# A change to a kernel

A Trainium2 kernel in raw Bass. Each change is traced through the code before it is run; then its result is given, and at the end why.

## The inputs

From the reference program:

~~~python
kernel_name = 'mk_gnn_resnorm_d2_gnn_r8_0d7f06'
~~~

The reference program's inputs, by name, type and shape:

~~~text
x: float32 [12500, 128]
src: int32 [212500]
dst: int32 [212500]
edge_attr_128: float32 [212500, 128]
L0_gnn_WQ: float32 [128, 128]
L0_gnn_WK: float32 [128, 128]
L0_gnn_WV: float32 [128, 128]
L0_gnn_WE: float32 [128, 128]
L0_gnn_bn_gamma: float32 [128]
L0_gnn_bn_beta: float32 [128]
L1_gnn_W: float32 [128, 128]
L1_gnn_att_src: float32 [128]
L1_gnn_att_dst: float32 [128]
L1_gnn_bias_gat: float32 [128]
L1_gnn_W1: float32 [128, 128]
L1_gnn_b1: float32 [128]
L1_gnn_g1: float32 [128]
L1_gnn_be1: float32 [128]
L1_gnn_W2: float32 [128, 128]
L1_gnn_b2: float32 [128]
L1_gnn_g2: float32 [128]
L1_gnn_be2: float32 [128]
~~~

## The kernel

This version passes the check below. Parts that the changes do not touch are left out, as marked.

~~~python
from contextlib import ExitStack
import concourse.bass as bass
from concourse import mybir
F32 = mybir.dt.float32
I32 = mybir.dt.int32
ALU = mybir.AluOpType
ACT = mybir.ActivationFunctionType
AX = mybir.AxisListType.X
P = 128
D = 128
H = 8
DH = D // H
N = 12500
E = 212500
G = 512
NG = -(-N // G)
NP = NG * G
T = G // P
NB = NP // P
CE = 512
K = CE // P
U, V = 8, 16
B = 8
STAGES = 3
NC = -(-(-(-E // CE)) // V) * V
CR = 104
CJ = NC // CR
W = 64
# ... lines 29 to 39 left out
LEAD = 2
# ... lines 41 to 50 left out
    def __init__(self, eng, sem, start=0):
        self.eng, self.sem, self.start, self.n = eng, sem, start, 0
# ... lines 53 to 56 left out
def alone(eng, passed):
    eng.sem_inc(passed, 1)
def lead(eng, sems, by):
    for sem in sems:
        eng.sem_inc(sem, by)
# ... lines 62 to 75 left out
def exists(g):
    return not isinstance(g, int) or g < NG
# ... lines 78 to 98 left out
def window_base(nc, eng, m, c, j):
    base = eng.value_load(m["base_row"][0:1, bass.ds(c, 1)], min_val=0, max_val=N - 1)
    return nc.s_assert_within(base + j * W, 0, N - 1, skip_runtime_bounds_check_because="j*64 is at most the chunk's "
                              "largest destination less base[c]")
# ... lines 103 to 117 left out
def build(nc, xt, xk, src_cols, dst_rows, dst_cols, edges, weights, vectors, out):
    with ExitStack() as ctx:
        def sb(name, shape, dt=F32):
            return ctx.enter_context(nc.sbuf_tensor(name, shape, dt))
# ... lines 122 to 141 left out
        m["ident"] = sb("ident", [P, P])
# ... lines 143 to 145 left out
        m["passed"] = ctx.enter_context(nc.semaphore("passed"))
# ... lines 147 to 162 left out
def edges0(nc, m, xk, src_cols, dst_rows, dst_cols, edges, weights, vectors):
    with ExitStack() as ctx:
        sem = lambda name: counted(nc, ctx, m, name)
        sb = lambda name, shape, dt=F32: ctx.enter_context(nc.sbuf_tensor(name, shape, dt))
        ps = lambda name, shape: ctx.enter_context(nc.psum_tensor(name, shape, F32))
# ... lines 168 to 170 left out
        base_ready, base_stored, base_back = sem("base_ready"), sem("base_stored"), sem("base_back")
        ident_zero, made, step, scratch_free = sem("ident_zero"), sem("made"), sem("pro_step"), sem("scratch_free")
        projected, taken = sem("projected"), sem("taken")
        kv_stored = [sem(f"kv_stored{s}") for s in range(STAGES)]
        q_stored = [sem(f"q_stored{s}") for s in range(2)]
        rows = acc[0:CR, 0, 0:CJ * CE].rearrange("p (j e) -> p j e", e=CE)
        low = acc[0:CR, 0, CJ * CE:2 * CJ * CE].rearrange("p (j e) -> p j e", e=CE)
        rows_i = acc[0:CR, 0, 2 * CJ * CE:3 * CJ * CE].bitcast(I32).rearrange("p (j e) -> p j e", e=CE)
        cols_i = acc[:, 0, 3 * CJ * CE:3 * CJ * CE + NC * K].bitcast(I32).rearrange("p (c k) -> p c k", k=K)
        nodes_x = acc[:, 1, :].rearrange("p (g k q) -> p g k q", k=T, q=P)
        base_f = sb("base_f", [P, CJ])
        base_i = sb("base_i", [P, CJ], I32)
        far_f = sb("far_f", [P, CJ])
        far_i = sb("far_i", [P, CJ], I32)
        base_all_i = sb("base_all_i", [P, NC], I32)
        base_all = sb("base_all", [P, NC])
        far_row = sb("far_row", [P, NC + 1])
        kv_out = sb("kv_out", [P, STAGES, T, 2 * D])
        q_out = sb("q_out", [P, 2, T, D])
        kv_rows = m["kv_table"].rearrange("(g p k) d -> g p (k d)", k=T, p=P)
        q_rows = m["q_table"].rearrange("(g p k) d -> g p (k d)", k=T, p=P)
        src_in = [sem(f"src_in{i}") for i in range(2)]
        edge_in = [sem(f"edge_in{u}") for u in range(4)]
        window_in = [sem(f"window_in{u}") for u in range(4)]
        kv_in = m["rows_in"][0:U]
# ... lines 196 to 203 stand in the diff
        eat = sb("eat", [P, 4, CE])
        qw = sb("qw", [W, 4, D])
        local = sb("local", [W, 4, CE])
        line = sb("line", [P, 1])
        kv = sb("kv_g", [P, U, K, ROW0])
        hot = sb("hot", [P, 4, K, W])
        hott = sb("hott", [W, 2, CE])
        prod = sb("prod", [P, CE])
        score = sb("score", [P, 2, K * H])
        sums = sb("sums", [W, 2, D + H])
        ps_pair = ps("ps_pair", [P, 2, 2, CE])
        ps_eh = ps_pair[:, 0].rearrange("p b (k d) -> p b k d", d=D)
        ps_q = ps_pair[:, 1].rearrange("p b (k d) -> p b k d", d=D)
        ps_sum = ps("ps_sum", [P, 2, CE // 2])
        ps_turn = ps("ps_turn", [P, 2, CE])
        ps_iota = ps("ps_iota", [P, CE])[:, 0:W]
        regs = ctx.enter_context(ExitStack())
        block = ctx.enter_context(nc.Block())
        @block.sync
        def _(sp):
            sp.dma_start(rows_i, dst_rows.rearrange("(p j) e -> p j e", j=CJ)).then_inc(rows_in, 16)
            sp.dma_start(cols_i, dst_cols).then_inc(cols_in, 16)
            def load_src(first, i):
                sp.dma_start(idx[:, i], src_cols[:, bass.ds(first, B * K)]).then_inc(src_in[i], 16)
# ... lines 228 to 241 left out
                sp.wait_ge(taken, 2 * g + 2)
                sp.dma_start(kv_rows[g], kv_out[:, g % STAGES].rearrange("p k d -> p (k d)")).then_inc(kv_stored[g % STAGES], 16)
            sp.wait_ge(local_ready, 1)
            sp.dma_start(m["local_table"].rearrange("(p j) e -> p j e", j=CJ), low).then_inc(local_stored, 16)
            for g in range(6):
                store_kv(g)
            sp.wait_ge(base_stored, 32)
            sp.dma_start(m["base_row"][0:1, 0:NC], m["base_table"].unsqueeze(0)).then_inc(base_back, 16)
            sp.dma_start(m["base_row"][FAR_ROW:FAR_ROW + 1, 0:NC], m["far_table"].unsqueeze(0)).then_inc(base_back, 16)
            sp.dma_start(base_all_i[:], m["base_table"].partition_broadcast(P)).then_inc(base_back, 16)
            for g in range(6, NG):
                store_kv(g)
            sp.wait_ge(local_stored, 16)
            for u in range(4):
                load_local(u, u)
                load_edges(u, u)
            for g in range(NG):
                sp.wait_ge(taken, 2 * NG + g + 1)
                sp.dma_start(q_rows[g], q_out[:, g % 2].rearrange("p k d -> p (k d)")).then_inc(q_stored[g % 2], 16)
            sp.wait_ge(base_back, 48)
            for s in range(2):
                sp.wait_ge(q_stored[s], 16 * ((NG + 1 - s) // 2))
            load_bases(sp, m, bases[0:4], 0)
            for u in range(4):
                load_window(u, u)
# ... lines 267 to 273 stand in the diff
                    load_window(v, v)
                if v % B == 5 and not (peeled and c + 11 >= NC):
                    sp.wait_ge(kv_in[7], landed(c, v % U, 16 * K, U))
                    load_src((c - v) * K + (v // B + 2) * (B * K), v // B)
            over_chunks(sp, body, NC, V)
        @block.gpsimd
        def _(pool):
            nc.gpsimd.memset(m["ident"][:], 0.0).then_inc(ident_zero, 1)
            pool.wait_ge(ident_zero, 1)
            nc.gpsimd.affine_select(out=m["ident"][:], in_=m["ident"][:], compare_op=ALU.not_equal, fill=1.0,
                                    base=0, pattern=[[-1, P]], channel_multiplier=1).then_inc(made, 1)
            nc.gpsimd.iota(m["iota"][:], pattern=[[1, W]], base=0, channel_multiplier=0,
                           allow_small_or_imprecise_dtypes=True).then_inc(made, 1)
            nc.gpsimd.iota(m["shifts"][:], pattern=[[W, SHIFTS]], base=0, channel_multiplier=0,
                           allow_small_or_imprecise_dtypes=True).then_inc(made, 1)
            nc.gpsimd.memset(m["power"][:], -0.5).then_inc(made, 1)
            nc.gpsimd.iota(line[:], pattern=[[0, 1]], base=0, channel_multiplier=1,
                           allow_small_or_imprecise_dtypes=True).then_inc(made, 1)
            pool.wait_ge(scratch_free, 1)
            pool.wait_ge(local_stored, 16)
            nc.gpsimd.memset(acc[:, 0], 0.0).then_inc(clear, 1)
            def gather(c, v, last=False):
                u, i = v % U, v // B
                if u == 0:
                    pool.wait_ge(src_in[i], landed(c, v, 16, V))
                alone(pool, m["passed"])
                for k in range(-(-LAST // P) if last else K):
                    nc.gpsimd.indirect_dma_start(
                        out=kv[:, u, k, 0:2 * D], out_offset=None, in_=m["kv_table"],
                        in_offset=bass.IndirectOffsetOnAxis(ap=idx[:, i, u * K + k:u * K + k + 1],
                                                            axis=0)).then_inc(kv_in[u], 16)
            for s in range(STAGES):
                pool.wait_ge(kv_stored[s], 16 * (-(-(NG - s) // STAGES)))
            for u in range(U):
                gather(u, u)
            def body(c, v, peeled):
                pool.wait_ge(summed, c + 1 + LEAD)
                gather(c + U, (v + U) % V, peeled and c + U == NC - 1)
            over_chunks(pool, body, NC - U, V)
            pool.wait_ge(made, 5)
# ... lines 314 to 320 stand in the diff
                for piece, (first, end) in enumerate(XK_PIECES):
                    if g == first:
                        pe.wait_ge(xk_in[piece], 16)
                if g >= 2:
                    pe.wait_ge(taken, 2 * g - 2)
                for k in range(T):
                    mm = nc.tensor.matmul(ps_pair[:, g % 2, k // 2, at(k % 2, 2 * D)], nodes_x[:, g, k], wkv, start=True, stop=True)
                    if k % 2 == 1:
                        mm.then_inc(projected, 1)
            for g in range(NG):
                pe.wait_ge(taken, 2 * NG - 2 + g // 2 * 2 if g < 4 else 2 * NG + g - 3)
                for k in range(T):
                    mm = nc.tensor.matmul(ps_pair[:, 1 - g % 4 // 2, g % 2, at(k, D)], nodes_x[:, g, k], m["w"][:, WQ], start=True, stop=True)
                mm.then_inc(projected, 1)
            pe.wait_ge(made, 5)
            pe.wait_ge(taken, 3 * NG)
            def spread_out(c, u, first=False):
                b = u % 2
                pe.wait_ge(edge_in[u % 4], landed(c, u % 4, 16, 4))
                if not first:
                    pe.wait_ge(gated, c - 1 + LEAD)
                for k in range(K):
                    nc.tensor.matmul(ps_eh[:, b, k], eat[:, u % 4, at(k, P)], m["w"][:, WE], start=True, stop=True)
                pe.wait_ge(window_in[u % 4], landed(c, u % 4, 16, 4))
# ... lines 345 to 351 stand in the diff
                pe.wait_ge(valued, c + 1)
                pe.wait_ge(sums_out, c - 1 + LEAD)
                for k in range(K):
                    mm = nc.tensor.matmul(ps_sum[0:W, b, 0:D + H], hot[:, u % 4, k], kv[:, u, k, D:ROW0],
                                          start=(k == 0), stop=(k == K - 1))
                mm.then_inc(summed, 1)
            def turn_sums(c, u):
# ... lines 359 to 365 stand in the diff
            spread_out(0, 0, True)
            spread_out(1, 1, True)
            def body(c, u, peeled):
                sum_up(c, u)
                if not (peeled and c + 2 >= NC):
                    spread_out(c + 2, (u + 2) % U)
                turn_sums(c, u)
            over_chunks(pe, body, NC, U)
        @block.scalar
        def _(act):
            act.dma_start(m["w"][:], weights).then_inc(weights_in, 16)
            for piece, (first, end) in enumerate(XK_PIECES):
                act.dma_start(acc[:, 1, first * G:end * G], xk[:, first * G:end * G]).then_inc(xk_in[piece], 16)
            act.dma_start(m["vec"][:], vectors).then_inc(weights_in, 16)
            lead(act, [sums_out], LEAD)
            for g in range(NG):
                if g >= STAGES:
                    act.wait_ge(kv_stored[g % STAGES], 16 * (g // STAGES))
                for half in range(2):
                    act.wait_ge(projected, 2 * g + half + 1)
                    nc.scalar.activation(kv_out[:, g % STAGES, 2 * half:2 * half + 2].rearrange("p k d -> p (k d)"),
                                         ps_pair[:, g % 2, half], ACT.Identity).then_inc(taken, 1)
            for g in range(NG):
                if g >= 2:
                    act.wait_ge(q_stored[g % 2], 16 * (g // 2))
# ... lines 391 to 393 left out
            def keep_sums(c, u):
                b = u % 2
                act.wait_ge(summed, c + 1 + LEAD)
                act.wait_ge(turned, c - 1 + LEAD)
                nc.scalar.copy(sums[:, b], ps_sum[0:W, b, 0:D + H]).then_inc(sums_out, 1)
            def weigh(c, u):
                act.wait_ge(scored, c + 1)
# ... lines 401 to 409 left out
        def _(dve):
# ... lines 411 to 421 left out
            nc.vector.tensor_tensor(low, rows, base_f[0:CR, :].unsqueeze(2).to_broadcast([CR, CJ, CE]),
                                    ALU.subtract).then_inc(local_ready, 1)
            dve.wait_ge(cols_in, 16)
            do(nc.vector.tensor_copy(m["dst_local"][:], cols_i))
            dve.sem_inc(scratch_free, 1)
            dve.wait_ge(base_back, 48)
            do(nc.vector.tensor_copy(base_all[:], base_all_i[:]))
            do(nc.vector.tensor_tensor(m["dst_local"][:], m["dst_local"][:],
                                       base_all[:].unsqueeze(2).to_broadcast([P, NC, K]), ALU.subtract))
            reach = far_row[FAR_ROW:FAR_ROW + 1]
            do(nc.vector.tensor_copy(reach[:, 0:NC], m["base_row"][FAR_ROW:FAR_ROW + 1, 0:NC]))
            do(nc.vector.tensor_reduce(reach[:, NC:NC + 1], reach[:, 0:NC], AX, ALU.max))
            do(nc.vector.tensor_copy(m["base_row"][FAR_ROW:FAR_ROW + 1, NC:NC + 1], reach[:, NC:NC + 1]))
            dve.wait_ge(made, 5)
            do(nc.vector.memset(ps_turn[:, :, 0:2 * W], 0.0))
            do(nc.vector.tensor_copy(ps_iota, m["iota"][:]))
            lead(dve, [gated, added], LEAD)
            def one_hot(c, u):
                nc.vector.tensor_tensor(hot[:, u % 4],
                                        m["dst_local"][:, bass.ds(c, 1), :].rearrange("p a k -> p (a k)")
                                        .unsqueeze(2).to_broadcast([P, K, W]),
                                        ps_iota.unsqueeze(1).to_broadcast([P, K, W]),
                                        ALU.is_equal).then_inc(hot_ready, 1)
            def one_hot_turned(c, u):
                dve.wait_ge(local_in[u % 4], landed(c, u % 4, 16, 4))
                nc.vector.tensor_scalar(hott[:, u % 2], local[:, u % 4], line[0:W], None, ALU.is_equal).then_inc(hott_ready, 1)
            def attend(c, u):
# ... lines 449 to 455 stand in the diff
                dve.wait_ge(mult, c * 2 + 1)
                nc.vector.tensor_tensor(prod[:], prod[:], flat(ps_eh[:, b]), ALU.mult).then_inc(gated, 1)
                dve.wait_ge(gated, c + 1 + LEAD)
                nc.vector.tensor_reduce(score[:, b], prod[:].rearrange("p (h d) -> p h d", d=DH), AX,
                                        ALU.add).then_inc(mult, 1)
                dve.wait_ge(mult, c * 2 + 2)
                nc.vector.tensor_scalar(score[:, b], score[:, b], CLIP, -CLIP, ALU.min, ALU.max).then_inc(scored, 1)
            def value(c, u):
                dve.wait_ge(weighed, c + 1)
                values = kv[:, u, :, D:2 * D].rearrange("p k (h d) -> p k h d", d=DH)
                nc.vector.tensor_tensor(values, values, kv[:, u, :, 2 * D:ROW0].unsqueeze(3).to_broadcast([P, K, H, DH]),
                                        ALU.mult).then_inc(valued, 1)
            bases = base_registers(dve, regs, U, "dve0_base")
            def add_up(c, u):
                b = u % 2
                window = acc[:, 0:2, bass.ds(known_base(nc, dve, bases[u]), W)]
                dve.wait_ge(turned, c + 1 + LEAD)
                dve.wait_ge(added, c + LEAD)
                nc.vector.tensor_tensor(window, window, ps_turn[:, b, 0:2 * W].rearrange("p (a w) -> p a w", w=W),
                                        ALU.add).then_inc(added, 1)
            for c in range(3):
                one_hot(c, c)
            one_hot_turned(0, 0)
            one_hot_turned(1, 1)
# ... lines 480 to 497 left out
def far_windows0(nc, m, src_cols, edges):
    with ExitStack() as ctx:
        sem = lambda name: counted(nc, ctx, m, name)
        sb = lambda name, shape, dt=F32: ctx.enter_context(nc.sbuf_tensor(name, shape, dt))
        ps = lambda name, shape: ctx.enter_context(nc.psum_tensor(name, shape, F32))
        src_in, edge_in, kv_in = sem("far0_src_in"), sem("far0_edge_in"), sem("far0_kv_in")
        hot_ready, turned, copied = sem("far0_hot_ready"), sem("far0_turned"), sem("far0_copied")
        spread, scored, weighed = sem("far0_spread"), sem("far0_scored"), sem("far0_weighed")
        valued, summed, added, step = sem("far0_valued"), sem("far0_summed"), sem("far0_added"), sem("far0_step")
# ... lines 507 to 527 left out
        def _(pool):
            def body(c, j, visit):
                pool.wait_ge(src_in, visit * 16)
                alone(pool, m["passed"])
# ... lines 532 to 537 left out
        def _(pe):
            def body(c, j, visit):
                pe.wait_ge(edge_in, visit * 32)
                pe.wait_ge(hot_ready, visit)
                alone(pe, m["passed"])
                for k in range(K):
                    mm = nc.tensor.transpose(ps_hott[0:W, at(k, P)], hot[:, k], m["ident"][:])
                mm.then_inc(turned, 1)
                pe.wait_ge(copied, visit)
                alone(pe, m["passed"])
                for k in range(K):
                    nc.tensor.matmul(ps_q[:, k], hott[:, at(k, P)], qw[:], start=True, stop=True)
                for k in range(K):
                    mm = nc.tensor.matmul(ps_eh[:, k], eat[:, at(k, P)], m["w"][:, WE], start=True, stop=True)
                mm.then_inc(spread, 1)
                pe.wait_ge(valued, visit)
                alone(pe, m["passed"])
                for k in range(K):
                    nc.tensor.matmul(ps_sum[:, 0:W], kv[:, k, D:2 * D], hot[:, k], start=(k == 0), stop=(k == K - 1))
                for k in range(K):
                    mm = nc.tensor.matmul(ps_sum[0:H, W:2 * W], pex[:, k], hot[:, k], start=(k == 0), stop=(k == K - 1))
                mm.then_inc(summed, 1)
            over_far_windows(pe, m, body)
        @block.scalar
        def _(act):
            def body(c, j, visit):
                act.wait_ge(turned, visit)
                nc.scalar.copy(hott[:], ps_hott[0:W, :]).then_inc(copied, 1)
                act.wait_ge(scored, visit)
# ... lines 567 to 569 left out
        def _(dve):
            dve.sem_inc(step, 4)
            def body(c, j, visit):
                do = Steps(dve, step, visit * 4).ordered
                do(nc.vector.tensor_tensor(nodes[:], m["iota"][:], m["shifts"][:, bass.ds(j, 1)].to_broadcast([P, W]),
                                           ALU.add))
                nc.vector.tensor_tensor(hot[:], m["dst_local"][:, bass.ds(c, 1), :].rearrange("p a k -> p (a k)")
                                        .unsqueeze(2).to_broadcast([P, K, W]),
                                        nodes[:].unsqueeze(1).to_broadcast([P, K, W]),
                                        ALU.is_equal).then_inc(hot_ready, 1)
                dve.wait_ge(spread, visit)
# ... lines 581 to 584 left out
                nc.vector.tensor_scalar(score[:], score[:], CLIP, -CLIP, ALU.min, ALU.max).then_inc(scored, 1)
                dve.wait_ge(weighed, visit)
                values = kv[:, :, D:2 * D].rearrange("p k (h d) -> p k h d", d=DH)
                nc.vector.tensor_tensor(values, values, pex[:].unsqueeze(3).to_broadcast([P, K, H, DH]),
# ... lines 589 to 591 left out
                dve.wait_ge(summed, visit)
# ... lines 593 to 596 left out
def batch_norm_scale(nc, do, mv, rstd, scale, shift, gamma, beta):
    do(nc.vector.tensor_tensor(scale, rstd, gamma, ALU.mult))
    do(nc.vector.tensor_tensor(shift, mv[:, 0:1], scale, ALU.mult))
    return nc.vector.tensor_tensor(shift, beta, shift, ALU.subtract)
# ... lines 601 to 611 left out
def nodes0(nc, m, xt):
    with ExitStack() as ctx:
        done_with, m["used"] = m["used"], []
        sem = lambda name: counted(nc, ctx, m, name)
        sb = lambda name, shape, dt=F32: ctx.enter_context(nc.sbuf_tensor(name, shape, dt))
        ps = lambda name, shape: ctx.enter_context(nc.psum_tensor(name, shape, F32))
# ... lines 618 to 629 left out
        rate, both = m["rate"], m["both"]
        inv = sb("inv", [P, NB * H])
        stats = sb("bn_slices", [P, NG, 6])
        mv, scale, shift = sb("bn_mv", [P, 2]), sb("bn_scale", [P, 1]), sb("bn_shift", [P, 1])
# ... lines 634 to 681 left out
        def _(pe):
            nc.tensor.matmul(ps_wide[:, 0, 0:D], w[:, W1G], m["ident"][:], start=True, stop=True).then_inc(wt_turned, 1)
            def turn_den(piece):
                first, end = DEN_PIECES[piece]
                for i in range((end - first) * T):
                    mm = nc.tensor.matmul(ps_rows[:, piece, at(i, H)], acc[0:H, 1, at(first * T + i, P)],
                                          m["ident"][0:H, 0:H], start=True, stop=True)
                mm.then_inc(den_turned, 1)
            def spread_inv(g):
# ... lines 691 to 693 left out
                for k in range(T):
                    mm = nc.tensor.matmul(ps_wide[:, g % 2, at(k, P)], y[:, g % 4, at(k, P)], m["ident"][:], start=True, stop=True)
                mm.then_inc(inv_spread, 1)
# ... lines 697 to 712 left out
            def variance(g):
# ... lines 714 to 716 left out
                for k in range(T):
                    mm = nc.tensor.matmul(ps_small[:, g % 2, k:k + 1], sq[:, g % 2, at(k, P)], over_d[:], start=True, stop=True)
                mm.then_inc(var_made, 1)
            def multiply(g):
# ... lines 721 to 723 left out
                for k in range(T):
                    mm = nc.tensor.matmul(ps_xl[:, g % 2 * T + k, 0:ROW1], third[:, at(g * T + k, P)], waug[:],
                                          start=True, stop=True)
                mm.then_inc(rows_made, 1)
            centre(0)
            nc.tensor.matmul(ps_small[:, 0, 0:1], centre_w[:], shift[:], start=True, stop=True).then_inc(ct_made, 1)
# ... lines 730 to 739 left out
        def _(act):
            act.wait_ge(wt_turned, 1)
            nc.scalar.copy(w1gt[:], ps_wide[:, 0, 0:D]).then_inc(wt_copied, 1)
            for g in range(NG):
# ... lines 744 to 748 left out
                nc.scalar.copy(y[:, g % 4].rearrange("p (b d) -> p b d", d=DH),
                               inv[:, at(g, T * H)].unsqueeze(2).to_broadcast([P, T * H, DH])).then_inc(inv_wide, 1)
# ... lines 751 to 758 left out
        def _(dve):
            do = Steps(dve, h_step).ordered
            nc.vector.memset(over_d[:], 1.0 / D).then_inc(prepared, 1)
            nc.vector.tensor_scalar(centre_w[:], m["ident"][:], 1.0 / D, None, ALU.subtract).then_inc(prepared, 1)
# ... lines 763 to 805 left out
            def scale_rows(g):
# ... lines 807 to 809 left out
                    dve.wait_ge(row_out[g % 4], 16 * (g // 4))
                    dve.wait_ge(aside, g - 3)
                nc.vector.tensor_tensor(xl[:, g % 4], ps_xl[:, at(g % 2, T), 0:ROW1],
                                        rate[:, at(g, T)].unsqueeze(2).to_broadcast([P, T, ROW1]), ALU.mult).then_inc(scaled, 1)
            do(nc.vector.tensor_tensor(shift[:], mv[:, 0:1], scale[:], ALU.mult))
            nc.vector.tensor_tensor(shift[:], vec[:, BETA0:BETA0 + 1], shift[:], ALU.subtract).then_inc(shift_ready, 1)
            add_x(0)
            dve.wait_ge(ct_made, 1)
            nc.vector.tensor_copy(ct[:], ps_small[:, 0, 0:1]).then_inc(ct_ready, 1)
            add_x(1)
            add_x(2)
            for g in range(NG):
                add_eps(g)
                if exists(g + 3):
                    add_x(g + 3)
                if g >= 1:
                    scale_rows(g - 1)
            scale_rows(NG - 1)
def edges1(nc, m, src_cols):
    with ExitStack() as ctx:
        sem = lambda name: ctx.enter_context(nc.semaphore(name))
        sb = lambda name, shape, dt=F32: ctx.enter_context(nc.sbuf_tensor(name, shape, dt))
        ps = lambda name, shape: ctx.enter_context(nc.psum_tensor(name, shape, F32))
        src_in = [sem(f"src1_in{i}") for i in range(2)]
        ad_in = [sem(f"ad_in{u}") for u in range(U)]
# ... lines 835 to 842 stand in the diff
        self_step, self_ready, self_spread, self_kept = sem("self_step"), sem("self_ready"), sem("self_spread"), sem("self_kept")
        rate_spread, x1_ready, row_turned, row_kept = sem("rate_spread"), sem("x1_ready"), sem("row_turned"), sem("row_kept")
        x1_stored = [sem(f"x1_stored{b}") for b in range(NG // 5)]
        ones_set = sem("ones_set1")
        idx = sb("idx1", [P, 2, B * K], I32)
        adw = sb("adw", [P, U, W])
        xg = sb("xg", [P, V, K, ROW1])
        ones = m["w"][:, WQ]
        raw, off, pw = m["raw"], m["off"], m["pw"]
        top = sb("top", [P, 2, W])
        col = sb("col", [W, 2])
        newm = sb("newm", [P, 2, W])
        drop = sb("drop", [P, 2, W])
        pws = sb("pws", [P, 2, W])
        ps_lg = ps("ps_lg", [P, 4, G])
        lg, fade = ps_lg[:, :, 0:K * W].rearrange("p b (k w) -> p b k w", w=W), ps_lg[:, :, K * W:(K + 1) * W]
        ps_tops = ps("ps_tops", [P, 2, G])
        ps_top, ps_max = ps_tops[:, :, 0:P], ps_tops[:, :, P:P + W]
        ps_sum = ps("ps_sum1", [P, 2, CE // 2])
        ps_iota = ps("ps_iota1", [P, G])[:, 0:W]
        regs = ctx.enter_context(ExitStack())
        block = ctx.enter_context(nc.Block())
        acc, third = m["acc"], m["third"]
        rate, both, self_logit = m["rate"], m["both"], m["self_logit"]
        x1t = acc[:, 1].rearrange("p (g n) -> p g n", n=G)
        ad = off.rearrange("p k w -> p (k w)")[0:NB, 0:P]
        @block.sync
        def _(sp):
# ... lines 871 to 889 left out
            def body(c, u, peeled):
                if u % U == 0 and not (peeled and c + U >= NC):
                    load_bases(sp, m, bases, c + U)
                sp.wait_ge(largest, c + 1)
# ... lines 894 to 902 left out
        def _(pool):
            def gather(c, u, last=False):
                if u % B == 0:
                    pool.wait_ge(src_in[u // B], landed(c, u, 16, V))
                alone(pool, m["passed"])
# ... lines 908 to 914 left out
            def body(c, u, peeled):
                pool.wait_ge(summed, c + 1 + LEAD)
# ... lines 917 to 919 left out
        def _(pe):
            lead(pe, [summed], LEAD)
            nc.tensor.matmul(ps_tops[0:NB, 0, 0:P], both[:, :, 1], m["ident"][:], start=True, stop=True).then_inc(ad_turned, 1)
            def spread_rate(g):
                if g >= 2:
                    pe.wait_ge(x1_ready, g - 1)
                for k in range(T):
                    mm = nc.tensor.matmul(ps_lg[:, g % 2, at(k, P)], rate[:, g * T + k:g * T + k + 1].to_broadcast([P, P]),
                                          m["ident"][:], start=True, stop=True)
                mm.then_inc(rate_spread, 1)
            def spread_self(g):
                pe.wait_ge(self_ready, 1)
                if g >= 2:
                    pe.wait_ge(self_kept, g - 1)
                for k in range(T):
                    mm = nc.tensor.matmul(ps_lg[:, 2 + g % 2, at(k, P)],
                                          self_logit[:, g * T + k:g * T + k + 1].to_broadcast([P, P]),
                                          m["ident"][:], start=True, stop=True)
                mm.then_inc(self_spread, 1)
            def turn_row(g):
                pe.wait_ge(x1_ready, g + 1)
                if g == 0:
                    pe.wait_ge(ad_copied, 1)
                if g >= 2:
                    pe.wait_ge(row_kept, g - 1)
                nc.tensor.matmul(ps_tops[:, g % 2], m["w"][:, W1G], x1t[:, g], start=True, stop=True).then_inc(row_turned, 1)
            spread_rate(0)
            for g in range(NG):
                spread_self(g)
                if exists(g + 1):
                    spread_rate(g + 1)
                turn_row(g)
# ... lines 952 to 963 stand in the diff
                for k in range(K):
                    nc.tensor.matmul(ps_sum[:, b, 0:W], xg[:, u, k, 0:D], pw[:, b, k], start=(k == 0), stop=(k == K - 1))
                nc.tensor.matmul(ps_sum[:, b, W:2 * W], ones, pws[:, b], start=True, stop=True).then_inc(summed, 1)
            for c in range(3):
                turn_top(c, c)
                spread_max(c, c)
            turn_top(3, 3)
            sum_up(0, 0)
            def body(c, u, peeled):
                if not (peeled and c + 3 >= NC):
                    spread_max(c + 3, (u + 3) % V)
                if not (peeled and c + 4 >= NC):
                    turn_top(c + 4, (u + 4) % V)
                if not (peeled and c + 1 >= NC):
                    sum_up(c + 1, (u + 1) % V)
            over_chunks(pe, body, NC, V)
        @block.scalar
        def _(act):
            lead(act, [weighed], LEAD)
            act.wait_ge(ad_turned, 1)
            nc.scalar.copy(ad, ps_tops[0:NB, 0, 0:P]).then_inc(ad_copied, 1)
            for g in range(NG):
                act.wait_ge(self_spread, g + 1)
                act.wait_ge(x1_ready, g + 1)
# ... lines 988 to 991 left out
            def weigh(c, u, j, first=False):
                b = u % 2
                base = known_base(nc, act, bases[j])
                act.wait_ge(shifted, c + 1)
                if not first:
                    act.wait_ge(summed, c - 1 + LEAD)
# ... lines 998 to 1000 left out
            def logits(c, u, first=False):
                if not first:
                    act.wait_ge(weighed, c - 3 + LEAD)
                act.wait_ge(ad_in[u % U], landed(c, u % U, 16, U))
                short = 16 * (K - -(-LAST // P)) if isinstance(c, int) and c == NC - 1 else 0
# ... lines 1006 to 1024 left out
        def _(dve):
# ... lines 1026 to 1047 left out
            dve.wait_ge(ad_stored, 16)
            def find_off(c, u):
                t = raw[:, u % 4]
                dve.wait_ge(summed_logit, c + 1)
                nc.vector.scalar_tensor_tensor(lg[:, u % 4], t, SLOPE, t, ALU.mult, ALU.max).then_inc(leaky, 1)
                nc.vector.tensor_tensor(off[:], m["dst_local"][:, bass.ds(c, 1), :].rearrange("p a k -> p (a k)")
                                        .unsqueeze(2).to_broadcast([P, K, W]),
                                        ps_iota.unsqueeze(1).to_broadcast([P, K, W]),
                                        ALU.not_equal).then_inc(off_ready, 1)
            def mask(c, u):
                t = lg[:, u % 4]
                dve.wait_ge(off_ready, c + 1)
                dve.wait_ge(leaky, c + 1)
                nc.vector.scalar_tensor_tensor(t, off[:], MASKED, t, ALU.mult, ALU.add).then_inc(masked, 1)
            def find_top(c, u):
                dve.wait_ge(masked, c + 1)
                nc.vector.tensor_reduce(top[:, u % 2], lg[:, u % 4].rearrange("p k w -> p w k"), AX,
                                        ALU.max).then_inc(largest, 1)
            def max_column(c, u):
                b = u % 2
                dve.wait_ge(turned, c + 1)
                nc.vector.tensor_reduce(col[:, b:b + 1], ps_top[0:W, b, 0:P], AX, ALU.max).then_inc(column, 1)
            bases = base_registers(dve, regs, U + 2, "dve1_base")
            def new_max(c, u, j, first=False):
                b = u % 2
# ... lines 1073 to 1079 stand in the diff
                b = u % 2
                dve.wait_ge(max_step, c + 1)
                nc.vector.tensor_tensor(drop[:, b], running, newm[:, b], ALU.subtract)
                nc.vector.tensor_tensor(lg[:, u % 4], lg[:, u % 4], newm[:, b].unsqueeze(1).to_broadcast([P, K, W]),
                                        ALU.subtract).then_inc(shifted, 1)
            def sum_slots(c, u):
                dve.wait_ge(weighed, c + 1 + LEAD)
                nc.vector.tensor_reduce(pws[:, u % 2], pw[:, u % 2].rearrange("p k w -> p w k"), AX,
                                        ALU.add).then_inc(slots_summed, 1)
            def rescale(c, u, j):
                window = acc[:, 0:2, bass.ds(known_base(nc, dve, bases[j]), W)]
                dve.wait_ge(weighed, c + 1 + LEAD)
                nc.vector.tensor_tensor(window, window, fade[:, u % 4].unsqueeze(1).to_broadcast([P, 2, W]),
                                        ALU.mult).then_inc(rescaled, 1)
                return window
            def add_up(c, u, window):
                dve.wait_ge(rescaled, c + 1)
                dve.wait_ge(summed, c + 1 + LEAD)
# ... lines 1098 to 1115 stand in the diff
                if u == 0:
                    load_bases(dve, m, bases[0:U] if peeled else bases, c)
                if not done(3):
                    max_column(c + 3, (u + 3) % U)
                if not done(4):
                    find_off(c + 4, (u + 4) % U)
                if not done(2):
                    running = new_max(c + 2, (u + 2) % U, u + 2)
                if not done(4):
                    mask(c + 4, (u + 4) % U)
                if not done(2):
                    shift(c + 2, (u + 2) % U, running)
                window = rescale(c, u, u)
                if not done(4):
                    find_top(c + 4, (u + 4) % U)
                add_up(c, u, window)
                if not done(1):
                    sum_slots(c + 1, (u + 1) % U)
                dve.wait_ge(added, c + 1)
            over_chunks(dve, body, NC, U)
def far_windows1(nc, m, src_cols):
    with ExitStack() as ctx:
        sem = lambda name: ctx.enter_context(nc.semaphore(name))
        sb = lambda name, shape, dt=F32: ctx.enter_context(nc.sbuf_tensor(name, shape, dt))
        ps = lambda name, shape: ctx.enter_context(nc.psum_tensor(name, shape, F32))
        ones_set = sem("far1_ones_set")
        src_in, ad_in, xl_in = sem("far1_src_in"), sem("far1_ad_in"), sem("far1_xl_in")
        summed_logit, largest, turned = sem("far1_summed_logit"), sem("far1_largest"), sem("far1_turned")
        column, spread, shifted = sem("far1_column"), sem("far1_spread"), sem("far1_shifted")
        weighed, summed, added, step = sem("far1_weighed"), sem("far1_summed"), sem("far1_added"), sem("far1_step")
# ... lines 1146 to 1152 left out
        col = sb("far1_col", [W, 1])
        ps_top, ps_max, ps_sum = ps("far1_ps_top", [P, G]), ps("far1_ps_max", [P, G]), ps("far1_ps_sum", [P, CE])
# ... lines 1155 to 1165 left out
        def _(pool):
            def body(c, j, visit):
                pool.wait_ge(src_in, visit * 16)
                alone(pool, m["passed"])
# ... lines 1170 to 1175 left out
        def _(pe):
            pe.wait_ge(ones_set, 1)
            def body(c, j, visit):
                pe.wait_ge(largest, visit)
                alone(pe, m["passed"])
                nc.tensor.transpose(ps_top[0:W, 0:P], top[:], m["ident"][:]).then_inc(turned, 1)
                pe.wait_ge(column, visit)
                nc.tensor.matmul(ps_max[:, 0:W], col[:].to_broadcast([W, P]), m["ident"][0:W, 0:W],
                                 start=True, stop=True).then_inc(spread, 1)
# ... lines 1185 to 1187 left out
                for k in range(K):
                    mm = nc.tensor.matmul(ps_sum[:, W:2 * W], ones[:], pw[:, k], start=(k == 0), stop=(k == K - 1))
                mm.then_inc(summed, 1)
            over_far_windows(pe, m, body)
        @block.scalar
        def _(act):
            def body(c, j, visit):
# ... lines 1195 to 1200 left out
                act.wait_ge(shifted, visit)
# ... lines 1202 to 1206 left out
        def _(dve):
            nc.vector.memset(ones[:], 1.0).then_inc(ones_set, 1)
            dve.sem_inc(step, 6)
            def body(c, j, visit):
                do = Steps(dve, step, visit * 6).ordered
                do(nc.vector.tensor_tensor(nodes[:], m["iota"][:], m["shifts"][:, bass.ds(j, 1)].to_broadcast([P, W]),
                                           ALU.add))
                do(nc.vector.tensor_tensor(off[:], m["dst_local"][:, bass.ds(c, 1), :].rearrange("p a k -> p (a k)")
                                           .unsqueeze(2).to_broadcast([P, K, W]),
                                           nodes[:].unsqueeze(1).to_broadcast([P, K, W]), ALU.not_equal))
# ... lines 1217 to 1219 left out
                nc.vector.tensor_reduce(top[:], lg[:].rearrange("p k w -> p w k"), AX, ALU.max).then_inc(largest, 1)
                dve.wait_ge(turned, visit)
                nc.vector.tensor_reduce(col[:], ps_top[0:W, 0:P], AX, ALU.max).then_inc(column, 1)
                base = window_base(nc, dve, m, c, j)
                running = third[:, bass.ds(base, W)]
                dve.wait_ge(spread, visit)
                do(nc.vector.tensor_tensor(newm[:], running, ps_max[:, 0:W], ALU.max))
                nc.vector.tensor_tensor(drop[:], running, newm[:], ALU.subtract)
                nc.vector.tensor_tensor(lg[:], lg[:], newm[:].unsqueeze(1).to_broadcast([P, K, W]),
                                        ALU.subtract).then_inc(shifted, 1)
                window = acc[:, 0:2, bass.ds(base, W)]
                dve.wait_ge(weighed, visit)
                do(nc.vector.tensor_tensor(window, window, fade[:].unsqueeze(1).to_broadcast([P, 2, W]), ALU.mult))
                dve.wait_ge(summed, visit)
# ... lines 1234 to 1237 left out
def nodes1(nc, m, out):
    with ExitStack() as ctx:
        sem = lambda name: ctx.enter_context(nc.semaphore(name))
        sb = lambda name, shape, dt=F32: ctx.enter_context(nc.sbuf_tensor(name, shape, dt))
        ps = lambda name, shape: ctx.enter_context(nc.psum_tensor(name, shape, F32))
# ... lines 1243 to 1264 left out
        scale, shift, dev = sb("scale1", [P, 2]), sb("shift1", [P, 2]), sb("dev1", [P, 2])
# ... lines 1266 to 1301 left out
        def _(pe):
# ... lines 1303 to 1317 left out
            for g in range(NG):
# ... lines 1319 to 1324 left out
                for k in range(T):
                    nc.tensor.matmul(ps_y[:, g % 4, k], third[:, at(g * T + k, P)], centre2[:], start=True, stop=False)
                    mm = nc.tensor.matmul(ps_y[:, g % 4, k], r[:, g % 4, at(k, P)], centre1[:], start=False, stop=True)
                mm.then_inc(y_turned, 1)
        @block.scalar
        def _(act):
            def hidden(g):
                if g >= 4:
                    act.wait_ge(lin2, g - 3)
                nc.scalar.activation(r[:, g % 4, 0:SG], acc[:, 0, at(g, SG)], ACT.Relu, bias=shift[:, 0:1],
# ... lines 1335 to 1347 left out
            def last_relu(g):
                if g >= 4:
                    act.wait_ge(y_turned, g - 3)
                nc.scalar.activation(r[:, g % 4], acc[:, 1, at(g, G)], ACT.Relu, bias=shift[:, 1:2],
# ... lines 1352 to 1365 left out
        def _(dve):
            dve.wait_ge(bias_made, 1)
            nc.vector.tensor_tensor(bias[:], ps_bias[:, 0:1], vec[:, B1:B1 + 1], ALU.add).then_inc(bias_ready, 1)
            nc.vector.tensor_scalar(centre1[:], m["ident"][:], 1.0 / D, None, ALU.subtract).then_inc(centres_made, 1)
            nc.vector.tensor_scalar(centre2[:], m["ident"][:], 1.0 / D, 2.0, ALU.subtract, ALU.mult).then_inc(centres_made, 1)
# ... lines 1371 to 1397 left out
            do(nc.vector.tensor_tensor(shift[:, 0:1], mean[:], scale[:, 0:1], ALU.mult))
            do(nc.vector.tensor_tensor(shift[:, 0:1], vec[:, BE1:BE1 + 1], shift[:, 0:1], ALU.subtract))
            nc.vector.scalar_tensor_tensor(shift[:, 0:1], bias[:], scale[:, 0:1], shift[:, 0:1], ALU.mult, ALU.add).then_inc(scaled, 1)
# ... lines 1401 to 1420 left out
            batch_norm_scale(nc, do, mv[:, 1], dev[:, 1:2], scale[:, 1:2], shift[:, 1:2], vec[:, G2:G2 + 1],
# ... lines 1422 to 1431 left out
            def normalise(g):
# ... lines 1433 to 1435 left out
                nc.vector.tensor_tensor(xo[:, g % 3], ps_y[:, g % 4], lrs[:, g % 2].unsqueeze(2).to_broadcast([P, T, D]),
# ... lines 1437 to 1470 left out
~~~

## The check

Each version is built for the chip and then run in the instruction-level simulator with its race detector on. The run must end, and the outputs must be finite and agree with the reference within bounds. A version can fail by a data race, a semaphore race, a deadlock, NaN or inf, wrong values, a read of memory that it has not written, or a refusal by the build. The simulator fills memory that was never written with NaN and refuses most reads of bytes that still belong to an earlier tile.

## Change 1, to the kernel above

~~~diff
--- before.py
+++ after.py
@@ -196,8 +196,8 @@
         local_in = [sem(f"local_in{u}") for u in range(4)]
         local_ready, local_stored, line_made = sem("local_ready"), sem("local_stored"), sem("line_made")
         hot_ready, hott_ready = sem("hot_ready"), sem("hott_ready")
-        sums_out, turned = sem("sums_out"), sem("sums_turned")
-        spread, gated, scored = sem("spread"), sem("gated"), sem("scored")
+        sums_out, turned = sem("sums_out"), sem("spread_and_turned")
+        gated, scored = sem("gated"), sem("scored")
         weighed, valued, summed, added = sem("weighed"), sem("valued"), sem("summed"), sem("added")
         mult, clear = sem("mult"), sem("cleared")
         idx = sb("idx", [P, 2, B * K], I32)
@@ -267,7 +267,7 @@
             def body(c, v, peeled):
                 if v == 0:
                     load_bases(sp, m, bases[0:V - 4] if peeled else bases, c + 4)
-                sp.wait_ge(spread, c + 1 + LEAD)
+                sp.wait_ge(turned, c + 1)
                 if not (peeled and c + 4 >= NC):
                     load_local(c + 4, v)
                     load_edges(c + 4, v)
@@ -314,7 +314,7 @@
             pool.wait_ge(clear, 1)
         @block.tensor
         def _(pe):
-            lead(pe, [spread, summed, turned], LEAD)
+            lead(pe, [summed], LEAD)
             wkv = m["w"][:, WK:WV + 1, :].rearrange("p a d -> p (a d)")
             pe.wait_ge(weights_in, 32)
             for g in range(NG):
@@ -345,7 +345,8 @@
                 pe.wait_ge(hott_ready, c + 1)
                 for k in range(K):
                     mm = nc.tensor.matmul(ps_q[:, b, k], hott[:, b, at(k, P)], qw[:, u % 4], start=True, stop=True)
-                mm.then_inc(spread, 1)
+                if first:
+                    mm.then_inc(turned, 1)
             def sum_up(c, u):
                 b = u % 2
                 pe.wait_ge(hot_ready, c + 1)
@@ -359,7 +360,6 @@
                 b = u % 2
                 pe.wait_ge(sums_out, c + 1 + LEAD)
                 pe.wait_ge(added, c - 1 + LEAD)
-                alone(pe, m["passed"])
                 nc.tensor.matmul(ps_turn[:, b, 0:W], sums[:, b, 0:D], m["ident"][0:W, 0:W], start=True, stop=True)
                 nc.tensor.matmul(ps_turn[0:H, b, W:2 * W], sums[:, b, D:D + H], m["ident"][0:W, 0:W],
                                  start=True, stop=True).then_inc(turned, 1)
@@ -449,7 +449,7 @@
                 b = u % 2
                 short = 16 * (K - -(-LAST // P)) if isinstance(c, int) and c == NC - 1 else 0
                 flat = lambda v: v.rearrange("p k d -> p (k d)")
-                dve.wait_ge(spread, c + 1 + LEAD)
+                dve.wait_ge(turned, c + 1)
                 dve.wait_ge(kv_in[u], landed(c, u, 16 * K, U) - short)
                 nc.vector.tensor_tensor(prod[:].rearrange("p (k d) -> p k d", d=D), ps_q[:, b],
                                         kv[:, u, :, 0:D], ALU.mult).then_inc(mult, 1)
@@ -835,8 +835,8 @@
         xl_in = m["rows_in"]
         past = [16 * K * (NC // U) - (16 * (K - 1) if u == U - 1 else 0) if u < U else 0 for u in range(V)]
         summed_logit, leaky, off_ready, masked = sem("summed_logit"), sem("leaky"), sem("off_ready"), sem("masked")
-        largest, turned, column = sem("largest"), sem("max_turned"), sem("max_column")
-        spread, max_step, shifted = sem("max_spread"), sem("max_step"), sem("shifted")
+        largest, turned, column = sem("largest"), sem("max_turned_and_spread"), sem("max_column")
+        max_step, shifted = sem("max_step"), sem("shifted")
         weighed, summed, rescaled, added, set_up = sem("weighed1"), sem("summed1"), sem("rescaled"), sem("added1"), sem("set_up")
         max_written, slots_summed = sem("max_written"), sem("slots_summed")
         ad_turned, ad_copied, ad_stored = sem("ad_turned"), sem("ad_copied"), sem("ad_stored")
@@ -952,12 +952,13 @@
             pe.wait_ge(row_kept, NG)
             def turn_top(c, u):
                 pe.wait_ge(largest, c + 1)
-                alone(pe, m["passed"])
                 nc.tensor.matmul(ps_top[0:W, u % 2, 0:P], top[:, u % 2], m["ident"][:], start=True, stop=True).then_inc(turned, 1)
             def spread_max(c, u):
                 pe.wait_ge(column, c + 1)
-                nc.tensor.matmul(ps_max[:, u % 2, 0:W], col[:, u % 2:u % 2 + 1].to_broadcast([W, P]),
-                                 m["ident"][0:W, 0:W], start=True, stop=True).then_inc(spread, 1)
+                mm = nc.tensor.matmul(ps_max[:, u % 2, 0:W], col[:, u % 2:u % 2 + 1].to_broadcast([W, P]),
+                                      m["ident"][0:W, 0:W], start=True, stop=True)
+                if isinstance(c, int) and c == NC - 1:
+                    mm.then_inc(turned, 1)
             def sum_up(c, u):
                 b = u % 2
                 pe.wait_ge(slots_summed, c + 1)
@@ -1073,7 +1074,7 @@
                 running = third[:, bass.ds(known_base(nc, dve, bases[j]), W)]
                 if not first:
                     dve.wait_ge(max_written, c)
-                dve.wait_ge(spread, c + 1)
+                dve.wait_ge(turned, c + 2)
                 nc.vector.tensor_tensor(newm[:, b], running, ps_max[:, b, 0:W], ALU.max).then_inc(max_step, 1)
                 return running
             def shift(c, u, running):
@@ -1098,18 +1099,14 @@
                 nc.vector.tensor_tensor(window, window, ps_sum[:, u % 2, 0:2 * W].rearrange("p (a w) -> p a w", w=W),
                                         ALU.add).then_inc(added, 1)
             load_bases(dve, m, bases[0:2], 0)
-            for c in range(2):
+            for c in range(4):
                 find_off(c, c)
                 mask(c, c)
                 find_top(c, c)
-                max_column(c, c)
-                shift(c, c, new_max(c, c, c, c == 0))
-            for c in range(2, 4):
-                find_off(c, c)
-                mask(c, c)
-                find_top(c, c)
-                if c == 2:
-                    max_column(c, c)
+                if c >= 1:
+                    max_column(c - 1, c - 1)
+                if c >= 2:
+                    shift(c - 2, c - 2, new_max(c - 2, c - 2, c - 2, c == 2))
             sum_slots(0, 0)
             def body(c, u, peeled):
                 done = lambda ahead: peeled and c + ahead >= NC
~~~

### Trace

1. The hunks in order.
- edges0 semaphores: `spread` is removed and `turned` is renamed.
- SP body: waits `turned >= c+1` in place of `spread >= c+1+LEAD`.
- PE `lead`: only `summed` is led, so `turned` loses its initial +2.
- `spread_out`: increments `turned` only when `first`.
- `turn_sums`: `alone(pe, passed)` is removed.
- `attend`: waits `turned >= c+1`.
- edges1 semaphores: `spread` is removed.
- `turn_top`: `alone` is removed. `spread_max` increments `turned` only for c == NC-1.
- `new_max`: waits `turned >= c+2`.
- edges1 DVE prologue is reordered.

2. edges0 counts. NC = 416, LEAD = 2. The PE order is spread_out(0), spread_out(1), then per c: sum_up(c), spread_out(c+2), turn_sums(c). `turned` is 1 after spread_out(0), 2 after spread_out(1), and c+3 after turn_sums(c). In the old code the lead of 2 also gave c+3 after turn_sums(c). `add_up` waits `turned >= c+1+LEAD` = c+3, which is turn_sums(c), as before. `keep_sums` waits c+1. For c=0 and c=1 it now needs spread_out(0) and spread_out(1), which precede sum_up(0). For c≥2 it needs turn_sums(c-2), unchanged.

3. Does `turned >= c+1` imply that spread_out(c) is complete?
- c=0 needs 1, which is spread_out(0). c=1 needs 2, which is spread_out(1).
- c=2 needs 3, which is turn_sums(0), issued after spread_out(2).
- c=200 needs turn_sums(198), issued after spread_out(200).
- c=415 needs turn_sums(413), issued after spread_out(415); that spread is issued because 413+2 < 416.

The Trainium skill, "TensorE: Matmul & The Clock Gate", states that matmuls start and end in program order, so one increment on the last matmul is sound. This covers `ps_q` and `ps_eh` for `attend`, and `eat` and `qw` for the SP reloads. The `local` slot is covered through `hott_ready`, which spread_out(c) waits on.

4. Does the later signal create a cycle in edges0? attend(c) now needs turn_sums(c-2). That needs `sums_out >= c+1` (keep_sums(c-2)) and `added >= c-1` (add_up(c-4)), and it follows sum_up(c-2), which needs value(c-2).
- value(c-2) before attend(c) was already needed, since spread_out(c) follows sum_up(c-2).
- add_up(c-4) must precede attend(c) on DVE. keep_sums(c-2) must not stand behind weigh(c) on ACT.
- The DVE order (lines 480 to 497) and the ACT order (401 to 409) are left out.
- SP trip c loads chunk c+4 after turn_sums(c-2), which depends only on chunks up to c, so there is no cycle through SP.

The printed lines show no cycle.

5. Removal of `alone` in `turn_sums`. The waits are `sums_out >= c+3` and `added >= c+1`, followed by two matmuls. The first has no increment and the second increments `turned`. `alone` was a sequencer increment of `passed` between the waits and the first matmul. The waits still precede that matmul in PE's stream. What `passed` was for is not printed; `counted` and any wait on `passed` are left out. No printed line waits on it.

6. edges1 PE order: T0 S0 T1 S1 T2 S2 T3, sum_up(0), then per c: S(c+3), T(c+4), sum_up(c+1). `turned` is c+1 after T(c), so `max_column`'s wait of c+1 is unchanged. `new_max(c)` waits c+2, which is T(c+1). T(c+1) directly follows S(c) in the prologue (S0 T1, S1 T2, S2 T3) and in the body. For the last chunk, new_max(415) needs 417. T0 to T415 give 416, and S(415), issued in trip 412, gives 417 if c is an int there. Trip 412 lies in the last group of 16. `logits` uses the same `isinstance(c, int) and c == NC - 1` test, which points to int indices in peeled trips; `over_chunks` itself is left out. In trip 412, T(416) is skipped, so the count closes.

7. The edges1 prologue on DVE runs:
- F0 (find_off, mask, find_top)
- F1, MC0
- F2, MC1, NM0 and shift0
- F3, MC2, NM1 and shift1

MC0 needs T0, which needs F0. NM0 needs T1, which needs F1 and, in PE order, S0, which needs MC0. Both are earlier on DVE. NM1 needs T2, after S1 (MC1) and F2, also earlier. F(c) waits `summed_logit >= c+1` from ACT. F2 now precedes shift0, and F3 precedes shift1. If ACT issued weigh(0) before logits(2), a cycle would form. ACT's order (1006 to 1024) is left out. In the steady body, find_off(c+4) already precedes shift(c+2), which is the same distance of two.

8. Reuse of `top[:, u % 2]`. find_top(c) overwrites the slot that T(c-2) read. F2 follows MC0, which waited on T0. F3 follows MC1, which waited on T1. In the body, find_top(c+4) follows MC(c+3), which waited on `turned >= c+4`. The reuse is ordered.

9. Reuse of `col[:, b]`. MC(c) overwrites the column that S(c-2) read, and it waits on T(c), which follows S(c-1) and S(c-2) on PE. Matmul order closes it.

10. PSUM `ps_tops` is [P, 2, 512], one bank per slot b, holding both `ps_top` and `ps_max`. The Trainium skill, "PSUM — Partial Sum Buffer", warns that two engines on one bank and quadrant collide even on disjoint columns. Bank b sees T(c) write, MC(c) read, S(c) write, NM(c) read, T(c+2) write.
- T to MC is ordered by `turned`, MC to S by `column`, and S to NM by step 6.
- NM(c) to T(c+2) in the body: T(c+4) waits `largest >= c+5`, from find_top(c+4), which DVE issues after new_max(c+2). The wait `max_step` in `shift` lies between them. This is ordered.
- In the old prologue NM0 preceded F2.

11. The new prologue breaks that last link. The DVE order is find_top(2), MC1, NM0. T2 writes `ps_top[0:W, 0, 0:P]` in bank 0, partitions 0 to 63. Its prerequisites are `largest >= 3` (find_top(2)) and S1 ahead of it, which waits `column >= 2` (MC1). NM0 comes after MC1 and reads `ps_max[:, 0, 0:W]`, bank 0, all partitions. After MC1, PE runs S1 and then T2 while DVE runs NM0, whose wait `turned >= 2` is already met. No semaphore orders NM0 against T2. The columns are disjoint (0:128 against 128:192), but the bank and quadrants 0 and 1 are shared.

12. The same holds on bank 1. T3 waits on find_top(3) and follows S2, which waits on MC2. NM1 is issued after MC2 and reads bank 1. NM1 waits `turned >= 3` and `max_written >= 1`, and neither wait involves T3. The later overwrites are safe: S2 follows MC2, which follows NM0 and the `max_step` wait, and S3 follows MC3 in the same way after NM1.

13. Weighing. The semaphore counts close in both phases, and a deadlock would depend on lines left out. The printed prologue leaves a PE write (T2, T3) and a DVE read (NM0, NM1) of one PSUM bank without any order on every schedule. The forecast is a failure by PSUM bank conflict in the edges1 prologue, first at T2 against new_max(0). A pass would need a detector that tracks bytes rather than banks.

Verdict before the run: it fails with a data race (chance of passing: 22 in 100).

### Result

The version failed with a data race.

~~~text
PsumBankConflict: PSUM bank conflict (core 0): PE WRITE(ps_tops) and the earlier DVE READ(ps_tops) both use PSUM bank 4, partitions 0-31, and nothing orders them: the earlier instruction is DVE instruction #3535 and engine PE is only synchronized with DVE instructions through #3534.
Prior Instruction I-7784 : DVE TensorTensor out=[dt.float32@newm_set:[[128, 128], [1, 64]]] in=[dt.float32@third_set:R[DVE_tmp_7787][[12800, 128], [1, 64]], dt.float32@ps_tops_set+128:[[1024, 128], [1, 64]]] op=AluOpType.max  update:S[max_step]++1
Current Instruction I-6545 :  PE Matmult wait:S[largest]>=3 out=[dt.float32@ps_tops_set:[[1024, 64], [1, 128]]] in=[dt.float32@ident_set:[[128, 128], [1, 128]], dt.float32@top_set:[[128, 128], [1, 64]]] start_tensor_calc=True stop_tensor_calc=True tile_size=(128, 64) tile_position=(0, 0)  update:S[max_turned_and_spread]++1
~~~

## Trying a fix

Step 11 found this: the DVE read `update:S[max_step]++1` is #3535, `new_max(0)`; the PE write with `S[largest]>=3` is `turn_top(2)`, ordered only through #3534. Step 12 gives bank 1's twin. The prologue must finish `new_max(c)` before `find_top(c + 2)`, keeping `find_top(c + 1)` ahead.

~~~diff
--- before.py
+++ after.py
@@ -1106,6 +1106,6 @@
                 if c >= 1:
                     max_column(c - 1, c - 1)
-                if c >= 2:
-                    shift(c - 2, c - 2, new_max(c - 2, c - 2, c - 2, c == 2))
+                if 1 <= c <= 2:
+                    shift(c - 1, c - 1, new_max(c - 1, c - 1, c - 1, c == 1))
             sum_slots(0, 0)
             def body(c, u, peeled):
~~~

`new_max(0)` and `shift(0)`, with its `max_step` wait, now precede `find_top(2)`; chunk 1 likewise precedes `find_top(3)`. So `largest` orders both PE writes. `turned >= 2` and `turned >= 3` need only `find_top(1)` with `max_column(0)`, and `find_top(2)` with `max_column(1)`, all earlier on DVE. Left-out ACT order could still deadlock, but `turn_top(2)` ran, so `logits(2)` did not need `shift(0)`. A later hidden fault is the larger risk. Chance of passing: 88 in 100.

The patched version passed the check.

The pass confirms the repair in the simulator, including the one pair of step 12, and excludes the ACT-order deadlock that the forecast left open; the patched version was not run on a chip. It cures the fault: each `ps_max` read and its `max_step` wait now precede the `find_top` that releases the next write. Given up is the prologue's start of chunks 2 and 3 ahead of `shift(0)` and `shift(1)`; the shared semaphore `turned` stays.

## Why change 1 failed

The deciding rule comes from the Trainium skill, "PSUM — Partial Sum Buffer": two engines on one bank and quadrant collide even on disjoint columns.

In the kernel before the change, `new_max(0)` and the `max_step` wait in `shift` came before `find_top(2)`, and the same calls for chunk 1 came before `find_top(3)`. The increment of `largest` therefore carried the end of each read to PE.

By that page, a chip on which the two accesses overlap raises `PSUM_COLLISION` and can return wrong data to the reader (not run).

The trace in hindsight. The forecast was right. Step 11 decided it, naming the pair in the message: `turn_top(2)` against `new_max(0)`. Steps 4, 5, 6 and 7 rested on left-out lines: the DVE and ACT orders, the use of `passed`, and int indices in `over_chunks`. The patched version differs only in the edges1 prologue, so its pass settles the doubts of steps 4 to 6 in the simulator. For step 7, the failing run had already released `turn_top(2)` before `shift(0)`, so ACT did not hold `logits(2)` behind `weigh(0)`. Whether `find_top(3)` could also stand before `shift(1)` is not shown, as the patched version no longer needs it. The message settles step 13's doubt: the detector tracks banks.

To carry over. When a pipeline prologue is reordered and PE writes a PSUM bank that another engine reads, check that each such read is still complete before some increment that the next PE write into the same bank and quadrant waits for, directly or through an earlier wait on PE. Disjoint columns, as of two views of one bank, do not replace that order. Compare the prologue's order with the steady body's.
